# A change to a kernel

A Trainium2 kernel in raw Bass. Each change is traced through the code before it is run; then its result is given, and at the end why.

## The inputs

From the reference program:

~~~python
kernel_name = 'mk_decoder_postln_d2_seqx_r8_1349e8'
~~~

The reference program's inputs, by name, type and shape:

~~~text
x: float32 [4, 256, 256]
ctx_1024: float32 [4, 256, 128]
mask_BxS2_bf1: bool [4, 256]
L0_attn_weight_qkv: float32 [768, 256]
L0_attn_weight_out: float32 [256, 256]
L0_xattn_in_proj_w: float32 [256, 128]
L0_xattn_conv_w: float32 [256, 4]
L0_xattn_conv_b: float32 [256]
L0_xattn_x_proj_w: float32 [40, 256]
L0_xattn_dt_proj_w: float32 [256, 8]
L0_xattn_dt_proj_b: float32 [256]
L0_xattn_A_log: float32 [256, 16]
L0_xattn_D: float32 [256]
L0_ffn_Wr: float32 [256, 8]
L0_ffn_br: float32 [8]
L0_ffn_Wd: float32 [8, 256, 16]
L0_ffn_bd: float32 [8, 16]
L0_ffn_Wu: float32 [8, 16, 256]
L0_ffn_bu: float32 [8, 256]
L1_attn_Wq: float32 [256, 256]
L1_attn_Wk: float32 [256, 256]
L1_attn_Wv: float32 [256, 256]
L1_attn_Wo: float32 [256, 256]
L1_xattn_Wq: float32 [256, 2048]
L1_xattn_Wk: float32 [128, 1024]
L1_xattn_Wv: float32 [128, 1024]
L1_xattn_Wo: float32 [2048, 256]
L1_ffn_Wg: float32 [256, 8]
L1_ffn_W1: float32 [8, 256, 352]
L1_ffn_W3: float32 [8, 256, 352]
L1_ffn_W2: float32 [8, 352, 256]
L1_ffn_sw1: float32 [256, 352]
L1_ffn_sw3: float32 [256, 352]
L1_ffn_sw2: float32 [352, 256]
~~~

## The kernel

This version passes the check below. Parts that the changes do not touch are left out, as marked.

~~~python
from contextlib import ExitStack
import numpy as np
import concourse.bass as bass
from concourse import mybir
F32 = mybir.dt.float32
BF16 = mybir.dt.bfloat16
U32 = mybir.dt.uint32
U8 = mybir.dt.uint8
ALU = mybir.AluOpType
ACT = mybir.ActivationFunctionType
AX = mybir.AxisListType
P = 128
B, S, D = 4, 256, 256
T = B * S
NT = T // P
KD = D // P
HEADS, DH = 16, 16
CTX = 128
DI, DS, DC, DR = 256, 16, 4, 8
# ... lines 20 to 34 left out
    def inc(self, step=1):
        self.n += step
        _LAST[:] = [(self.sem, self.n)]
        return self.sem, step
    def nth(self, i, step=1):
        return self.sem, (i + 1) * step
# ... lines 41 to 43 left out
    def inc(self):
        _LAST[:] = [(self.sem, self.value)]
        return self.sem, 1
class Banks:
    def __init__(self, ctx, nc, name, n):
        self.banks = [ctx.enter_context(nc.psum_tensor(f"{name}{i}", [P, 512], F32)) for i in range(n)]
        self.filled = Signal(ctx, nc, f"{name}_filled")
        self.drained = [Signal(ctx, nc, f"{name}{i}_drained") for i in range(n)]
        self.table, self.used = {}, 0
    def take(self, pe, *use):
        i, k = self.used % len(self.banks), self.used // len(self.banks)
        assert use not in self.table
        self.table[use] = (i, k, self.used)
        self.used += 1
        if k:
            pe.wait_ge(self.drained[i].sem, k)
        return self.banks[i]
    def get(self, eng, *use):
        i, _, n = self.table[use]
        eng.wait_ge(*self.filled.nth(n))
        return self.banks[i]
    def full(self, *use):
        return self.filled.nth(self.table[use][2])
    def drain(self, *use):
        i, k, _ = self.table[use]
        return Drained(self.drained[i].sem, k + 1)
    def empty(self, *use):
        i, k, _ = self.table[use]
        return self.drained[i].sem, k + 1
class Engine:
    def __init__(self, eng):
        self.eng, self.passed = eng, {}
    def wait_ge(self, sem, value):
        if self.passed.get(id(sem), 0) < value:
            self.eng.wait_ge(sem, value)
            self.passed[id(sem)] = value
STEPS = {"ssm_front": 7, "attn0": 8, "ssm": DS + 7, "fold": 8, "moe0": 11, "attn1": 21, "xattn": 2 * (XH + 5) + 2,
         "route": 5, "shared": 5}
ORDER = """
# ... lines 83 to 113 left out
    attn1 3 2, xattn 2 1, attn1 3 2, xattn 2 2, route 0 1, attn1 3 1, xattn 2 1, route 0 1, xattn 2 2,
    attn1 3 1, xattn 2 2, attn1 3 1, xattn 2 1, route 0 1, xattn 2 2, attn1 3 1, xattn 2 1, route 0 1,
    xattn 2 3, xattn 3 3, route 1 1, xattn 3 4, route 1 1, xattn 3 17, route 1 1, xattn 3 13, route 1 2,
    route 2 1, xattn 3 3, route 2 1, xattn 3 4, route 2 1, shared 0 2, route 2 2, route 3 1, shared 0 1,
# ... lines 118 to 126 stand in the diff
        name, b, steps = entry.split()
        if (name, b) not in running:
            running[name, b] = stages[name](int(b))
        for _ in range(int(steps)):
            next(running[name, b])
    assert all(next(stage, None) is None for stage in running.values())
def decoder(nc, a, out):
    ctx = ExitStack()
    with ctx:
        def sb(name, shape, dt=F32):
            return ctx.enter_context(nc.sbuf_tensor(name, shape, dt))
# ... lines 138 to 141 left out
        ident = sb("ident", [P, P])
# ... lines 143 to 148 left out
        du = sb("du", [P, 2, B, S])
        silu_z = sb("silu_z", [P, 2, D])
        NBC = 4
        bc_all = sb("bc_all", [P, NBC, 2, S])
# ... lines 153 to 175 left out
        NB, NSTATE = 2, 3
        decay = sb("decay", [P, NB, 2, S])
        drive = sb("drive", [P, NB, 2, S])
        state = sb("state", [P, NSTATE, 2, S])
# ... lines 180 to 199 left out
        one, one_again = arena("arena_one", 13872)
        w_qk1 = one([KD, 2 * D])
        w_v1 = one([KD, D])
        w_o1 = one([KD, D])
        qk_rot = one([2, 4 * D])
        q_feat = one([4, S])
# ... lines 206 to 217 stand in the diff
        in_ssm, in_ssm_again = view_of(on_ssm, 3158)
        in_pt = in_ssm([DI])
        x_pt = in_ssm([2, 2 * DS + DR])
        dt_pt = in_ssm([DI])[2 * DS:2 * DS + DR, :]
# ... lines 222 to 224 left out
        bcd = in_ssm([T])[0:2 * DS + DR, :]
# ... lines 226 to 231 left out
        w_1 = one([E, KD, HID])
        w_3 = one([E, KD, HID])
        e_gate = one([3 * P])
        e_hid = one([2, 3 * P])
        ws_3 = e_hid.rearrange("p a b -> p (a b)")[:, 0:KD * HID].rearrange("p (k c) -> p k c", k=KD)
        ws_1 = one([KD, HID])
# ... lines 238 to 279 left out
        hs = state[:, :, :, :].rearrange("p n e s -> p n (e s)")
        ws_2 = decay[:, :, :, :].rearrange("p n e s -> p (n e s)")[:, 0:3 * D].rearrange("p (c d) -> p c d", c=3)
        x5_feat = bc_all[:, :, :, :].rearrange("p a b c -> p (a b c)").rearrange("p (k t) -> p k t", k=KD)
        xd_tok, xd_feat, oe = delta, du, u
# ... lines 284 to 289 stand in the diff
        psum = Banks(ctx, nc, "psum", 7)
        x_psum = psum
        o_psum = Banks(ctx, nc, "o_psum", 1)
        names = """ld_attn0 ld_ssm ld_const ld_moe0 ld_x ld_rope ld_attn1 ld_w13 ld_w2 ld_shared ld_route
            ld_ws2
            zeroed xd_scattered0 xd_scattered1 xd_scattered2 xd_scattered3 xd_loaded oe_stored oe_gathered0 oe_gathered1 oe_gathered2 oe_gathered3
            out_stored act_step dve_step
# ... lines 297 to 303 stand in the diff
            ox_used route_arg route_exp oh_ready slots_ready home_ready""".split()
        sg = {n: signal(n) for n in names}
        drive_rows = [signal(f"drive_rows{i}") for i in range(NBC)]
        seen_rows = [signal(f"seen_rows{i}") for i in range(NBC)]
# ... lines 308 to 323 stand in the diff
            if who == "T":
                return sg["y_added_pe"].nth(before * DS + n)
            return sg["y_added_" + NAMES[who]].nth(before * (DS - 1) + max(n - 1, 0))
        block = ctx.enter_context(nc.Block())
        loads = dict(ld_ssm=5, ld_attn0=3, ld_const=4, ld_x=1, ld_moe0=7, ld_mask=1, ld_ctx=1,
                     ld_rope=1, ld_attn1=3, ld_w13=2, ld_w2=1, ld_shared=2, ld_route=5, ld_ws2=1)
        def loaded(name):
            return sg[name].sem, 16 * loads[name]
# ... lines 332 to 335 left out
        def _(eng):
            pe = Engine(eng)
            mm, tr = nc.tensor.matmul, nc.tensor.transpose
            def turn(name, b, tiles, psum=psum):
                ps = psum.take(pe, name, b)
                for k in range(KD):
                    for h in range(2):
                        ins = tr(ps[:, k * S + h * P:k * S + h * P + P], tiles(h, k), ident[:, :])
                ins.then_inc(*psum.filled.inc())
            def project(name, b, feat, w):
                ps = psum.take(pe, name, b)
                for h in range(2):
                    for k in range(KD):
                        ins = mm(ps[:, h * D:(h + 1) * D], feat(h, k), w[:, k, :], start=(k == 0), stop=(k == KD - 1))
                ins.then_inc(*psum.filled.inc())
            def ssm_front(b):
                cols = slice(b * S, (b + 1) * S)
                pe.wait_ge(*loaded("ld_ssm"))
                ps = psum.take(pe, "xin", b)
                for et in range(2):
                    ins = mm(ps[:, et * S:(et + 1) * S], in_pt[:, et * P:(et + 1) * P], ctx_t[:, cols],
                             start=True, stop=True)
                ins.then_inc(*psum.filled.inc())
                yield
                yield
                ps = psum.take(pe, "bc", b)
                for et in range(2):
                    pe.wait_ge(*sg["u_ready"].nth(2 * b + et))
                    ins = mm(ps[0:2 * DS + DR, 0:S], x_pt[:, et, :], u[:, et, b, :], start=(et == 0), stop=(et == 1))
                ins.then_inc(*psum.filled.inc())
                yield
# ... lines 367 to 378 stand in the diff
                    ps = psum.take(pe, name, t)
                    for k in range(KD):
                        ins = mm(ps[:, 0:c1 - c0], x0_feat[:, k, t * P:(t + 1) * P], w_qkv[:, k, c0:c1],
                                 start=(k == 0), stop=(k == KD - 1))
                    ins.then_inc(*psum.filled.inc())
            def attn0(b):
                pe.wait_ge(*loaded("ld_attn0"))
# ... lines 386 to 390 left out
                pe.wait_ge(*loaded("ld_const"))
# ... lines 392 to 394 left out
                pe.wait_ge(*psum.empty("o0t", b))
                project("proj0", b, lambda h, k: xx_feat[:, k, h * P:(h + 1) * P], w_o0)
                yield
# ... lines 398 to 403 stand in the diff
                            pe.wait_ge(*loaded("ld_const"))
                        pe.wait_ge(*seen(b * DS + n))
                        mm(o_psum.banks[0][:, :], ident[:, :], state[:, (b * DS + n) % NSTATE, :, :].rearrange("p e s -> p (e s)"),
                           start=(n == 0), stop=(n == DS - 1)).then_inc(*sg["y_added_pe"].inc())
                    yield
                pe.wait_ge(*sg["y_ready"].nth(b))
                ps = psum.take(pe, "yt", b)
                for lt in range(2):
                    for et in range(2):
                        ins = tr(ps[:, lt * DI + et * P:lt * DI + (et + 1) * P], y_sum[:, et, lt * P:(lt + 1) * P],
                                 ident[:, :])
                ins.then_inc(*psum.filled.inc())
                yield
                yield
            def moe0(b):
                pe.wait_ge(*sg["x2_ready"].nth(2 * b + 1))
                pe.wait_ge(*loaded("ld_moe0"))
# ... lines 421 to 423 left out
                ps = psum.take(pe, "gate0", b)
                for h in range(2):
                    for k in range(KD):
                        ins = mm(ps[:, h * E:(h + 1) * E], x_feat[:, k, h * P:(h + 1) * P], w_r[:, k, :],
                                 start=(k == 0), stop=(k == KD - 1))
                ins.then_inc(*psum.filled.inc())
# ... lines 430 to 432 left out
                ins.then_inc(*psum.filled.inc())
# ... lines 434 to 441 left out
                ins.then_inc(*psum.filled.inc())
# ... lines 443 to 446 left out
                mm(ps[:, 0:S], spread[:, :], w_e_t[:, :], start=True, stop=True).then_inc(*psum.filled.inc())
# ... lines 448 to 454 left out
                ins.then_inc(*psum.filled.inc())
                yield
                yield
            def scores(b, g, j0):
# ... lines 459 to 466 left out
                for ps in pair:
                    mm(ps[:, 2 * P:3 * P], ident_bf[:, :], mask_qk[:, :], start=False,
                       stop=True).then_inc(*psum.filled.inc())
            def attn1(b):
                pe.wait_ge(*sg["x3_ready"].nth(2 * b + 1))
                pe.wait_ge(*loaded("ld_attn1"))
# ... lines 473 to 475 left out
                for h in range(2):
# ... lines 477 to 480 left out
                    ins.then_inc(*psum.filled.inc())
# ... lines 482 to 485 left out
                for name, c0 in (("q1t", 0), ("k1t", 2 * D)):
                    for m in range(2):
# ... lines 488 to 492 left out
                        ins.then_inc(*psum.filled.inc())
# ... lines 494 to 500 left out
                for g in range(4 + 2):
                    if g < 4:
                        scores(b, g, 0)
                    if 1 <= g < 5:
# ... lines 505 to 509 left out
                        ins.then_inc(*psum.filled.inc())
# ... lines 511 to 513 left out
                    if 1 <= g < 5:
                        c = g - 1
                        for i in range(2):
# ... lines 517 to 519 left out
                            ins.then_inc(*psum.filled.inc())
                    if g >= 2:
# ... lines 522 to 531 left out
                        ins.then_inc(*psum.filled.inc())
# ... lines 533 to 666 left out
            for e in range(E + 1):
# ... lines 668 to 676 left out
                if e:
# ... lines 678 to 682 left out
                    ins.then_inc(*psum.filled.inc())
        @block.vector
        def _(eng):
# ... lines 686 to 691 left out
            def norm_stats(b, get, k=0):
# ... lines 693 to 700 left out
                V.tensor_scalar(ln_var[:, k, :], ln_mv[:, k, :, 1], EPS, None,
                                ALU.add).then_inc(*sg["var_ready"].inc())
                norms[1][k] = norms[0]
                norms[0] += 1
            def norm_scale(b, done, k=0):
                v.wait_ge(*sg["rstd_ready"].nth(norms[1][k]))
                for h in range(2):
                    V.tensor_scalar(x_tok[:, 2 * b + h, :], ln_r[:, k, h, :], ln_mv[:, k, h, 0:1],
                                    ln_rs[:, k, h:h + 1], ALU.subtract, ALU.mult).then_inc(*done.inc())
                v.wait_ge(*last())
            def add_branch(b, name, *use):
                def get(k):
                    ps = psum.get(v, name, *use)
                    V.tensor_tensor(ln_r[:, k, :, :].rearrange("p a b -> p (a b)"), ps[:, :],
                                    T2(x_tok, b).rearrange("p a b -> p (a b)"),
                                    ALU.add).then_inc(*psum.drain(name, *use).inc())
                return get
            v.wait_ge(*loaded("ld_ssm"))
            v.wait_ge(*sg["a_exp"].nth(0))
            V.tensor_scalar(a_neg[:, :, :], ssm_p[:, :, 7:23], -1.0, None, ALU.mult).then_inc(*sg["a_ready"].inc())
            def ssm_front(b):
# ... lines 722 to 726 left out
                for j in range(DC):
                    for et in range(2):
                        o, src = tmp_a[:, et, :], x_pad[:, et, j:j + S]
                        if j == 0:
                            V.tensor_scalar(o, src, ssm_p[:, et, 0:1], ssm_p[:, et, 4:5],
                                            ALU.mult, ALU.add).then_inc(*sg["dve_step"].inc())
                        else:
                            V.scalar_tensor_tensor(o, src, ssm_p[:, et, j:j + 1], o, ALU.mult, ALU.add).then_inc(
# ... lines 735 to 741 left out
                for et in range(2):
                    V.tensor_scalar(xb[:, et, :], ps[:, et * S:(et + 1) * S], ssm_p[:, et, 5:6], 0.0,
                                    ALU.add, ALU.max).then_inc(*(psum.drain("dp", b) if et else sg["dve_step"]).inc())
# ... lines 745 to 756 left out
            def attn0(b):
# ... lines 758 to 788 left out
                v.wait_ge(*loaded("ld_x"))
# ... lines 790 to 793 left out
            def ssm(b):
                v.wait_ge(*sg["delta_ready"].nth(b))
                v.wait_ge(*sg["decay_clear"].nth(0))
                y = o_psum.banks[0][:, :].rearrange("p (e s) -> p e s", e=2) if ADD[b] == "T" else y_sum
                for i in range(DS + 3):
                    k = b * DS + i
                    if i >= 4 and ADD[b] == "D":
                        k = b * DS + i - 3
                        v.wait_ge(*seen(k))
                        if i == 4:
                            v.wait_ge(*seen(k - 1))
                            if b:
                                v.wait_ge(*psum.full("yt", b - 1))
                        else:
                            v.wait_ge(*added(k - 1))
# ... lines 809 to 821 stand in the diff
                        v.wait_ge(*sg["decay_ready"].nth(2 * k + 1))
# ... lines 823 to 839 stand in the diff
                    v.wait_ge(*psum.full("yt", b - 1))
                for et in range(2):
                    V.scalar_tensor_tensor(y_sum[:, et, :], u[:, et, b, :], ssm_p[:, et, 6:7], y[:, et, :],
                                           ALU.mult, ALU.add).then_inc(*sg["dve_step"].inc())
                v.wait_ge(*last())
                v.wait_ge(*sg["silu_z_ready"].nth(b))
                V.tensor_tensor(y_sum[:, :, :], y_sum[:, :, :], silu_z[:, :, :], ALU.mult).then_inc(
# ... lines 847 to 853 left out
            def first_of_max(g, score, hit, stat, rev, n, signal=None):
                shape = list(g.shape)
                lk(V.tensor_reduce(stat, g, AX.X, ALU.max))
                lk(V.tensor_tensor(hit, g, stat.unsqueeze(2).broadcast_to(shape), ALU.is_equal))
                lk(V.tensor_tensor(score, hit, rev.unsqueeze(1).broadcast_to(shape), ALU.mult))
                lk(V.tensor_reduce(stat, score, AX.X, ALU.max))
                lk(V.tensor_tensor(hit, score, stat.unsqueeze(2).broadcast_to(shape), ALU.is_equal), signal)
            def moe0(b):
                v.wait_ge(*loaded("ld_moe0"))
                v.wait_ge(*loaded("ld_const"))
                G = [g8[:, i, :, :] for i in range(10)]
                stat = small[:, 8:10]
                if b:
                    v.wait_ge(*psum.full("wt0", b - 1))
# ... lines 868 to 894 left out
                lk(V.tensor_tensor(h_w[:, :], h_relu[:, :], ps[:, 0:S], ALU.mult), psum.drain("spread0", b))
# ... lines 896 to 901 left out
            def attn1(b):
                yield
                v.wait_ge(*loaded("ld_rope"))
                for h in range(2):
# ... lines 906 to 910 left out
                    if b and not h:
                        v.wait_ge(*psum.full("k1t", b - 1, 1))
                        v.wait_ge(*psum.full("ptb", b - 1, 3, 1))
                    if not b and not h:
                        v.wait_ge(*psum.full("v0", NT - 1))
                    V.tensor_tensor(dst[:, :, :, 0], ps[:, :, :, 0], cos, ALU.mult).then_inc(*sg["dve_step"].inc())
                    V.tensor_tensor(dst[:, :, :, 1], ps[:, :, :, 1], cos, ALU.mult).then_inc(*sg["dve_step"].inc())
                    V.tensor_tensor(tb[:, :, :, 0], ps[:, :, :, 1], nsin, ALU.mult).then_inc(*sg["dve_step"].inc())
                    lk(V.tensor_tensor(tb[:, :, :, 1], ps[:, :, :, 0], sin, ALU.mult), psum.drain("qk1", b, h))
# ... lines 920 to 938 left out
                for h in range(2):
                    ps = psum.get(v, "on1", b, h)[:, :].rearrange("p (h c) -> p h c", h=HEADS)
                    if b and not h:
                        v.wait_ge(*psum.full("o1t", b - 1))
# ... lines 943 to 955 left out
            def xattn(b):
                if not b:
                    v.wait_ge(*loaded("ld_mask"))
# ... lines 959 to 962 left out
                for i in range(XH + 5):
# ... lines 964 to 969 left out
                    if 1 <= i < XH + 1:
# ... lines 971 to 973 left out
                        if h >= NX:
                            v.wait_ge(*x_psum.full("pxt", b, h - NX))
# ... lines 976 to 981 left out
                def get(k):
                    ps = o_psum.get(v, "ox", b)
                    V.scalar_tensor_tensor(ln_r[:, k, :, :].rearrange("p a b -> p (a b)"), ps[:, :],
                                           mask_any[:, b:b + 1], T2(x_tok, b).rearrange("p a b -> p (a b)"),
                                           ALU.mult, ALU.add).then_inc(*o_psum.drain("ox", b).inc())
# ... lines 987 to 989 left out
            def route(b):
# ... lines 991 to 996 left out
                v.wait_ge(*loaded("ld_route"))
# ... lines 998 to 1030 left out
            def shared(hf):
                for c, (_, m) in enumerate(HC):
                    v.wait_ge(*x_psum.empty("sh1", hf, c))
                    ps = x_psum.get(v, "sh3", hf, c)
                    V.tensor_tensor(hs[0:m, c, :], hs[0:m, c, :], ps[0:m, :], ALU.mult).then_inc(
                        *x_psum.drain("sh3", hf, c).inc())
                    yield
                for t in range(0, 4, 2):
# ... lines 1039 to 1042 left out
                    V.tensor_tensor(xt, xt, ps[:, :], ALU.add).then_inc(*psum.drain("sh2", hf, t).inc())
# ... lines 1044 to 1050 left out
            for e in range(E):
                ps = psum.get(v, "e3", e)
                v.wait_ge(*psum.empty("e1", e))
                if e >= 2:
                    v.wait_ge(*psum.full("e2", e - 2))
                V.tensor_tensor(e_hid[:, e % 2, 0:2 * P], e_gate[:, 0:2 * P], ps[:, 0:2 * P], ALU.mult).then_inc(
                    *sg["dve_step"].inc())
                V.tensor_tensor(e_hid[0:96, e % 2, 2 * P:3 * P], e_gate[0:96, 2 * P:3 * P], ps[0:96, 2 * P:3 * P],
                                     ALU.mult).then_inc(*psum.drain("e3", e).inc())
            for b in range(B + 1):
                if b < B:
                    def get(k):
                        v.wait_ge(*sg[f"oe_gathered{b}"].nth(1, 16))
                        for h in range(2):
                            t = 2 * b + h
                            V.scalar_tensor_tensor(ln_r[:, k, h, :], og[:, t, :], gate[:, t:t + 1], x_tok[:, t, :],
                                                   ALU.mult, ALU.add).then_inc(*sg["dve_step"].inc())
# ... lines 1068 to 1071 left out
        def _(eng):
            act = Engine(eng)
            A = nc.scalar.activation
            def copy(dst, src, signal=None):
                return A(dst, src, ACT.Copy).then_inc(*(signal or sg["act_step"]).inc())
            def drain(dst, name, *use, cut=512, ring=psum):
                ps = ring.get(act, name, *use)
                src = ps[:, 0:cut]
                if len(dst.shape) == 3:
                    src = src.rearrange("p (a b) -> p a b", a=dst.shape[1])
                elif len(dst.shape) == 4:
                    src = src.rearrange("p (a b c) -> p a b c", a=dst.shape[1], b=dst.shape[2])
                return copy(dst, src, ring.drain(name, *use))
            act.wait_ge(*loaded("ld_ssm"))
            A(ssm_p[:, :, 7:23], ssm_p[:, :, 7:23], ACT.Exp).then_inc(*sg["a_exp"].inc())
            act.wait_ge(*sg["pads_clear"].nth(0))
            def ssm_front(b):
                if b:
                    act.wait_ge(*sg["conv_ready"].nth(2 * b - 1))
                drain(x_pad[:, :, DC - 1:], "xin", b)
                yield
                for et in range(2):
# ... lines 1094 to 1102 stand in the diff
                ps = psum.get(act, "dp", b)
                for et in range(2):
                    A(tmp_a[:, et, :], ps[:, et * S:(et + 1) * S], ACT.Abs, bias=ssm_p[:, et, 5:6]).then_inc(
                        *sg["size_ready"].inc())
# ... lines 1107 to 1116 stand in the diff
                    for t in qkv0_steps[b][i]:
                        drain(qkv[:, t, 0:512], "qk0", t)
                        drain(qkv[:, t, 512:768], "v0", t, cut=256)
                    if i == 2:
                        act.wait_ge(*sg["s0_arg"].nth(b))
                        A(s0[:, :, :, 0:b + 1], s0[:, :, :, 0:b + 1], ACT.Exp,
                          scale=float(DH) ** -0.5).then_inc(*sg["s0_exp"].inc())
                    yield
                if b:
                    act.wait_ge(*psum.full("proj0", b - 1))
# ... lines 1127 to 1129 left out
                if b == B - 1:
                    act.wait_ge(*sg["x1_ready"].nth(NT - 1))
                    nc.scalar.dma_start(ctx_tok, a["ctx_tok"]).then_inc(*sg["ld_ctx"].inc(16))
                    nc.scalar.dma_start(mask_raw, a["mask"].partition_broadcast(P)).then_inc(*sg["ld_mask"].inc(16))
                yield
            def ssm(b):
                act.wait_ge(*sg["a_ready"].nth(0))
                act.wait_ge(*sg["decay_clear"].nth(0))
# ... lines 1138 to 1146 stand in the diff
                    yield
                if b:
                    act.wait_ge(*sg["y_ready"].nth(b - 1))
                act.wait_ge(*sg["x1_ready"].nth(2 * b + 1))
                A(silu_z[:, :, :], T2(x_tok, b), ACT.Silu).then_inc(*sg["silu_z_ready"].inc())
                for _ in range(5):
                    yield
            def moe0(b):
# ... lines 1155 to 1157 left out
                A(g8[:, 1, :, :], g8[:, 0, :, :], ACT.Exp).then_inc(*sg["gate_exp"].inc())
                ps = psum.get(act, "hid0", b)
                A(h_relu[:, :], ps[:, 0:S], ACT.Relu, bias=b_d[:, 0:1]).then_inc(*psum.drain("hid0", b).inc())
                for _ in range(STEPS["moe0"] - 1):
                    yield
            def shifted_exp(b, g, j):
                act.wait_ge(*sg["max_ready"].nth(HEADS * b + 4 * g + j))
                ps = psum.get(act, "s1", b, 4 * g + j)
                A(p_qk[:, g % 2, j, :], ps[:, 0:P], ACT.Exp,
                  bias=neg_max[:, g % 2, j:j + 1]).then_inc(*sg["act_step"].inc())
                A(p_qk[:, g % 2, 4 + 2 * j:6 + 2 * j, :].rearrange("p a b -> p (a b)"), ps[:, P:3 * P], ACT.Exp,
                  bias=neg_max[:, g % 2, 4 + j:5 + j]).then_inc(*psum.drain("s1", b, 4 * g + j).inc())
            def attn1(b):
                act.wait_ge(*psum.full("hid0", b))
                drain(x_feat[:, :, :], "x3t", b)
                yield
                ps = psum.get(act, "v1", b)
                act.wait_ge(*sg["ones_ready"].nth(0))
                if b:
                    act.wait_ge(*psum.full("ov1", b - 1, 3))
                for h in range(2):
                    A(v_aug[:, h, :, 0:DH], ps[:, h * D:(h + 1) * D].rearrange("p (h d) -> p h d", h=HEADS),
                      ACT.Copy).then_inc(*(psum.drain("v1", b) if h else sg["act_step"]).inc())
                yield
                for m in range(2):
                    ps = psum.get(act, "q1t", b, m)
                    A(q_feat[:, 2 * m:2 * m + 2, :], ps[:, :].rearrange("p (k s) -> p k s", k=2), ACT.Copy,
                      scale=float(DH) ** -0.5).then_inc(*psum.drain("q1t", b, m).inc())
# ... lines 1186 to 1189 left out
                for g in range(4 + 2):
                    if 1 <= g < 5:
                        c = g - 1
                        if c >= 2:
                            act.wait_ge(*psum.full("ov1", b, c - 2))
# ... lines 1195 to 1201 stand in the diff
                            act.wait_ge(*psum.full("ptb", b, g - 2, 1))
                        shifted_exp(b, g, 0)
                        shifted_exp(b, g, 1)
                    yield
# ... lines 1206 to 1211 left out
                    if g >= 2:
                        drain(o_heads[:, g - 2, :], "ov1", b, g - 2, cut=S)
# ... lines 1214 to 1219 left out
            def fold(_):
                for h in range(XH):
                    ps = x_psum.get(act, "fold", h)
                    copy(m_q[:, h, :, :].rearrange("p a b -> p (a b)"), ps[:, 0:D])
                    copy(m_o[:, h, :], ps[:, D:2 * D], x_psum.drain("fold", h))
                    if h % 2:
                        yield
            def xattn(b):
                drain(xx_feat[:, :, :], "x4t", b, ring=x_psum)
                yield
                for i in range(XH + 5):
                    if 4 <= i < XH + 4:
# ... lines 1232 to 1234 left out
                        drain(ox_feat[:, h % 2, :], "pvx", b, h, cut=S, ring=x_psum)
                    yield
                    if 2 <= i < XH + 2:
# ... lines 1238 to 1240 left out
                        for qt in range(2):
                            A(px[:, j, qt, :], px[:, j, qt, :], ACT.Copy,
                              scale=x_inv[:, j, qt:qt + 1]).then_inc(*sg["pn_ready"].inc())
                    if 3 <= i < XH + 3:
                        h = i - 3
                        if h >= 2:
                            act.wait_ge(*x_psum.full("pvx", b, h - 2))
                        drain(px_t[:, h % 2, :, :], "pxt", b, h, ring=x_psum)
                    if i < XH:
                        if i >= 2:
                            act.wait_ge(*x_psum.full("sx", b, i - 2))
                        drain(qx_feat[:, i % 2, :], "qx", b, i, cut=S, ring=x_psum)
# ... lines 1253 to 1261 left out
            def route(b):
# ... lines 1263 to 1265 left out
                A(r8[:, 1, :, :], r8[:, 0, :, :], ACT.Exp).then_inc(*sg["route_exp"].inc())
                for _ in range(4):
                    yield
            def shared(hf):
                act.wait_ge(*sg["y_ready"].nth(B - 1))
                for c, (_, m) in enumerate(HC):
                    ps = x_psum.get(act, "sh1", hf, c)
                    if hf:
                        act.wait_ge(*psum.full("sh2", 0, 2))
                    A(hs[0:m, c, :], ps[0:m, :], ACT.Silu).then_inc(*x_psum.drain("sh1", hf, c).inc())
# ... lines 1276 to 1280 left out
            def expert_out(e):
                drain(oe[:, e, :], "e2", e, cut=D)
            for e in range(E):
# ... lines 1284 to 1286 left out
                A(e_gate[:, 0:2 * P], ps[:, 0:2 * P], ACT.Silu).then_inc(*sg["act_step"].inc())
                A(e_gate[0:96, 2 * P:3 * P], ps[0:96, 2 * P:3 * P], ACT.Silu).then_inc(*psum.drain("e1", e).inc())
# ... lines 1289 to 1292 left out
        def _(eng):
            pool = Engine(eng)
            G = nc.gpsimd
            G.memset(x_pad[:, :, 0:DC - 1], 0.0).then_inc(*sg["pool_step"].inc())
            G.memset(half_neg[:, :], -0.5).then_inc(*sg["pool_step"].inc())
            G.memset(small[:, :], 0.0).then_inc(*sg["pads_clear"].inc())
            pool.wait_ge(*last())
            G.memset(qk_rot.rearrange("p h (g z) -> p (h g) z", z=2 * DH)[:, :, DH:], 0.0).then_inc(
                *sg["pads_zeroed"].inc())
            norms = [0]
            def root(k=0):
# ... lines 1304 to 1306 left out
                G.tensor_tensor(ln_rs[:, k, :], ln_var[:, k, :], half_neg[:, :], ALU.pow).then_inc(
                    *sg["rstd_ready"].inc())
            G.memset(decay[:, :, :, 0:1], 0.0).then_inc(*sg["decay_clear"].inc())
            def ssm_front(b):
# ... lines 1311 to 1313 left out
                G.tensor_tensor(du[:, :, b, :], delta[:, :, b, :], u[:, :, b, :], ALU.mult).then_inc(
                    *sg["delta_ready"].inc())
# ... lines 1316 to 1320 left out
                root(1)
                yield
                yield
            def ssm(b):
# ... lines 1325 to 1344 stand in the diff
                        if i == 4:
                            pool.wait_ge(*seen(k - 1))
                            if b:
                                pool.wait_ge(*psum.full("yt", b - 1))
                        else:
                            pool.wait_ge(*added(k - 1))
                        G.tensor_tensor(y_sum[:, :, :],
                                        state[:, (k - 1) % NSTATE, :, :] if i == 4 else y_sum[:, :, :],
                                        state[:, k % NSTATE, :, :], ALU.add).then_inc(*sg["y_added_pool"].inc())
# ... lines 1354 to 1365 left out
            def attn1(b):
                if not b:
                    pool.wait_ge(*psum.full("v0", NT - 1))
                    G.memset(v_aug[:, :, :, DH:], 0.0).then_inc(*sg["pool_step"].inc())
                    pool.wait_ge(*last())
                    G.memset(v_aug[:, :, :, DH:DH + 1], 1.0).then_inc(*sg["ones_ready"].inc())
# ... lines 1372 to 1411 left out
        def _(eng):
            sp = Engine(eng)
            def load(dst, src, name):
                eng.dma_start(dst, src).then_inc(*sg[name].inc(16))
# ... lines 1416 to 1418 left out
            load(x_pt, a["x_pt"], "ld_ssm")
            load(dt_pt, a["dt_pt"], "ld_ssm")
# ... lines 1421 to 1423 left out
            load(ident[:, :], a["ident"], "ld_const")
            load(ident_bf[:, :], a["ident_bf"], "ld_const")
            load(mask_qk[:, :], a["mask_qk"], "ld_const")
            load(eid_rev[:, :], a["eid_rev"], "ld_const")
            load(x_tok[:, :, :], a["x"], "ld_x")
            load(w_r[:, :, :], a["w_r"], "ld_moe0")
            load(b_r[:, :], a["b_r"].partition_broadcast(P), "ld_moe0")
            load(w_d[:, :, :], a["w_d"], "ld_moe0")
            load(b_d[:, :], a["b_d"], "ld_moe0")
            load(w_u[:, :], a["w_u"], "ld_moe0")
# ... lines 1434 to 1441 stand in the diff
                              a["wx_q"][:, heads, :].rearrange("p h (k d) -> p (h k) d", k=KD)).then_inc(
                                  *fold_loaded[i].inc(16))
                eng.dma_start(wx_k[:, i, :], a["wx_k"][:, i, :]).then_inc(*fold_loaded[i].inc(16))
# ... lines 1445 to 1464 stand in the diff
            load(w_o1, a["w_o1"], "ld_attn1")
            for i in range(XKV):
                load_fold(i)
# ... lines 1468 to 1471 left out
            sp.wait_ge(*sg["x3_ready"].nth(NT - 1))
# ... lines 1473 to 1477 left out
            sp.wait_ge(*sg["x4_ready"].nth(2 * B - 1))
# ... lines 1479 to 1483 left out
            sp.wait_ge(*o_psum.empty("ox", B - 1))
            sp.wait_ge(*sg["x5_ready"].nth(2 * B - 1))
            load(w_2, a["w_2"], "ld_w2")
            for b in range(B):
                sp.wait_ge(*sg[f"xd_scattered{b}"].nth(1, 16))
            load(xd_tok, xd_dram[0:T, :].rearrange("(e p) d -> p e d", p=P), "xd_loaded")
            for e in range(E):
                sp.wait_ge(*psum.empty("e2", e))
                load(oe_dram[e * P:(e + 1) * P, :], oe[:, e, :], "oe_stored")
            for t in range(NT):
                sp.wait_ge(*sg["final_ready"].nth(t))
                load(out[t * P:(t + 1) * P, :], x_tok[:, t, :], "out_stored")
            sp.wait_ge(*sg["out_stored"].nth(NT - 1, 16))
# ... lines 1497 to 1516 left out
def kernel(**inputs):
# ... lines 1518 to 1529 left out
    arrays = dict(
# ... lines 1531 to 1534 left out
        x_pt=tiles(np.concatenate([xp[DR:], xp[:DR]], 0).T),
        dt_pt=w["L0_xattn_dt_proj_w"].T,
# ... lines 1537 to 1562 left out
~~~

## The check

Each version is built for the chip and then run in the instruction-level simulator with its race detector on. The run must end, and the outputs must be finite and agree with the reference within bounds. A version can fail by a data race, a semaphore race, a deadlock, NaN or inf, wrong values, a read of memory that it has not written, or a refusal by the build. The simulator fills memory that was never written with NaN and refuses most reads of bytes that still belong to an earlier tile.

## Change 1, to the kernel above

~~~diff
--- before.py
+++ after.py
@@ -118,9 +118,8 @@
     route 3 2, shared 0 2, shared 1 1, route 3 2, shared 1 4
 """
 NAMES = {"D": "dve", "P": "pool", "T": "pe"}
-DRIVE = "DDDD"
-SEEN = "DDDD"
-ADD = "TPPP"
+FORM = "PSSS"
+ADD = "PPPP"
 def run_layers(**stages):
     running = {}
     for entry in ORDER.split(","):
@@ -206,12 +205,14 @@
         k_feat = one([4, S])
         neg_max = one([2, 8])
         o_den = one([2, HEADS])
+        b_tok_one = one([2, DS])
         on_qkv0 = one([4096])
         on_ssm = one([3158])
         in_qkv0, in_qkv0_again = view_of(on_qkv0, 4096)
         x0_feat = in_qkv0([KD, T])
         w_qkv = in_qkv0([KD, 3 * D])
         in_qkv0_again()
+        b_tok_zero = on_qkv0[:, 3584:3584 + 2 * DS].rearrange("p (t n) -> p t n", t=2)
         p_qk = in_qkv0([2, 12, P])
         v_aug = in_qkv0([2, HEADS, 32])
         rot_b = p_qk[:, 0, 0:4, :].rearrange("p a b -> p (a b)")
@@ -284,6 +285,11 @@
         xd_tok = xd_tok[:, :, :, :].rearrange("p a b c -> p (a b c)").rearrange("p (e d) -> p e d", e=E)
         xd_feat = xd_feat[:, :, :, :].rearrange("p a b c -> p (a b c)").rearrange("p (k t) -> p k t", k=KD)
         oe = oe[:, :, :, :].rearrange("p a b c -> p (a b c)").rearrange("p (e d) -> p e d", e=E)
+        b_tok = [b_tok_zero, b_tok_one]
+        du_tok = [drive[:, i, :, :] for i in range(2)]
+        diag = bc_all[:, 0:2, 0, :].rearrange("p n (t s) -> p n t s", t=2)
+        def bcd_of(b):
+            return bcd[:, b * S:(b + 1) * S]
         bc_dram = nc.dram_tensor("bc_dram", (2, DS, B, S), F32).ap()
         xd_dram = nc.dram_tensor("xd_dram", (2 * T, D), F32).ap()
         oe_dram = nc.dram_tensor("oe_dram", (T, D), F32).ap()
@@ -297,7 +303,7 @@
             pool_step pads_clear final_ready u_ready conv_ready size_ready softplus_ready softplus_t
             softplus_w softplus_ln
             delta_ready a_ready a_exp s0_arg s0_exp o0_ready decay_ready decay_used
-            bc_stored0 bc_stored1 bc_stored2 bc_stored3 ld_mask ld_ctx driven_dve driven_pool seen_dve seen_pool y_added_dve y_added_pool y_added_pe
+            bc_stored0 bc_stored1 bc_stored2 bc_stored3 ld_mask ld_ctx driven_dve seen_dve y_added_dve y_added_pool y_added_pe diag_ready c_row_ready
             silu_z_ready
             y_ready x1_ready x2_ready x3_ready x4_ready x5_ready var_ready rstd_ready gate_arg gate_exp
             w_ready qk_ready pads_zeroed max_ready ones_ready decay_clear xinv_ready sexp_ready pn_ready
@@ -308,16 +314,24 @@
         fold_loaded = [signal(f"fold_loaded{i}") for i in range(XKV)]
         def bc_rows(b):
             return bc_dram[:, :, b, :].rearrange("j n s -> (j n) s")
+        def b_row(k):
+            return k - DS * sum(f != "S" for f in FORM[:k // DS])
+        def c_row(k):
+            return k - DS * FORM[:k // DS].count("P")
         def drive_row(k):
-            return drive_rows[k % NBC].nth(k // NBC, 16)
+            return drive_rows[b_row(k) % NBC].nth(b_row(k) // NBC, 16)
         def seen_row(k):
-            return seen_rows[k % NBC].nth(k // NBC, 16)
+            return seen_rows[c_row(k) % NBC].nth(c_row(k) // NBC, 16)
         def driven(k):
-            who = DRIVE[k // DS]
-            return sg["driven_" + NAMES[who]].nth(k - DS * sum(x != who for x in DRIVE[:k // DS]))
+            if FORM[k // DS] != "S":
+                return psum.full("drive", k // DS, k % DS)
+            return sg["driven_dve"].nth(b_row(k))
+        def scanned(k):
+            if FORM[k // DS] != "S":
+                return psum.empty("drive", k // DS, k % DS)
+            return sg["decay_used"].nth(b_row(k))
         def seen(k):
-            who = SEEN[k // DS]
-            return sg["seen_" + NAMES[who]].nth(k - DS * sum(x != who for x in SEEN[:k // DS]))
+            return sg["seen_dve"].nth(k)
         def added(k):
             b, n, who = k // DS, k % DS, ADD[k // DS]
             before = sum(x == who for x in ADD[:b])
@@ -367,12 +381,28 @@
                 pe.wait_ge(*psum.empty("bc", b))
                 ps = psum.take(pe, "dp", b)
                 for et in range(2):
-                    ins = mm(ps[:, et * S:(et + 1) * S], dt_pt[:, et * P:(et + 1) * P], bcd[2 * DS:2 * DS + DR, cols],
+                    ins = mm(ps[:, et * S:(et + 1) * S], dt_pt[:, et * P:(et + 1) * P], bcd_of(b)[2 * DS:2 * DS + DR, :],
                              start=True, stop=True)
                 ins.then_inc(*psum.filled.inc())
                 yield
-                yield
-                yield
+                if FORM[b] != "S":
+                    ps = psum.take(pe, "b_tok", b)
+                    for tt in range(2):
+                        for et in range(2):
+                            ins = mm(ps[:, tt * DS:(tt + 1) * DS], u[:, et, b, tt * P:(tt + 1) * P],
+                                     x_pt[:, et, 0:DS], start=(et == 0), stop=(et == 1))
+                    ins.then_inc(*psum.filled.inc())
+                yield
+                yield
+                if FORM[b] != "S":
+                    pe.wait_ge(*loaded("ld_const"))
+                    pe.wait_ge(*sg["delta_ready"].nth(b))
+                    ps = psum.take(pe, "du_tok", b)
+                    for tt in range(2):
+                        for et in range(2):
+                            ins = tr(ps[:, tt * DI + et * P:tt * DI + (et + 1) * P], du[:, et, b, tt * P:(tt + 1) * P],
+                                     ident[:, :])
+                    ins.then_inc(*psum.filled.inc())
                 yield
             def qkv0(t):
                 for name, c0, c1 in (("qk0", 0, 512), ("v0", 512, 768)):
@@ -398,6 +428,29 @@
                 yield
             def ssm(b):
                 for i in range(DS + 5):
+                    if FORM[b] != "S" and i < DS:
+                        n = i
+                        if n == 0:
+                            pe.wait_ge(*psum.empty("du_tok", b))
+                            pe.wait_ge(*psum.empty("bc", b))
+                            pe.wait_ge(*loaded("ld_const"))
+                        pe.wait_ge(*sg["diag_ready"].nth(2 * (b * DS + n) + 1))
+                        ps = psum.take(pe, "drive", b, n)
+                        for et in range(2):
+                            for tt in range(2):
+                                ins = mm(ps[:, et * S + tt * P:et * S + (tt + 1) * P],
+                                         du_tok[b][:, tt, et * P:(et + 1) * P], diag[:, n % 2, tt, :],
+                                         start=True, stop=True)
+                        ins.then_inc(*psum.filled.inc())
+                    if FORM[b] == "P" and i % 2 == 0 and 2 <= i <= DS:
+                        n = i - 2
+                        if n:
+                            pe.wait_ge(*seen(b * DS + n - 1))
+                        for m in range(2):
+                            ins = mm(o_psum.banks[0][:, m * S:(m + 1) * S],
+                                     ident[0:2 * DS, DS + n + m:DS + n + m + 1].broadcast_to([2 * DS, P]),
+                                     bcd_of(b)[0:2 * DS, :], start=True, stop=True)
+                        ins.then_inc(*sg["c_row_ready"].inc())
                     if ADD[b] == "T" and 3 <= i < DS + 3:
                         n = i - 3
                         if n == 0:
@@ -809,13 +862,13 @@
                         V.tensor_tensor(y_sum[:, :, :],
                                         state[:, (k - 1) % NSTATE, :, :] if i == 4 else y_sum[:, :, :],
                                         state[:, k % NSTATE, :, :], ALU.add).then_inc(*sg["y_added_dve"].inc())
-                    if i < DS and DRIVE[b] == "D":
+                    if i < DS and FORM[b] == "S":
                         k = b * DS + i
                         v.wait_ge(*drive_row(k))
                         if k >= NB:
-                            v.wait_ge(*sg["decay_used"].nth(k - NB))
+                            v.wait_ge(*scanned(k - NB))
                         V.tensor_tensor(drive[:, k % NB, :, :], du[:, :, b, :],
-                                        bc_all[:, k % NBC, 0, :].unsqueeze(1).broadcast_to([P, 2, S]),
+                                        bc_all[:, b_row(k) % NBC, 0, :].unsqueeze(1).broadcast_to([P, 2, S]),
                                         ALU.mult).then_inc(*sg["driven_dve"].inc())
                     if 1 <= i <= DS:
                         k = b * DS + i - 1
@@ -823,17 +876,26 @@
                         v.wait_ge(*driven(k))
                         if k >= NSTATE:
                             v.wait_ge(*added(k - NSTATE))
+                        by_pe = FORM[b] != "S"
+                        driven_by = (psum.get(v, "drive", b, k % DS)[:, :] if by_pe else
+                                     drive[:, k % NB, :, :].rearrange("p e s -> p (e s)"))
                         V.tensor_tensor_scan(state[:, k % NSTATE, :, :].rearrange("p e s -> p (e s)"),
-                                             decay[:, k % NB, :, :].rearrange("p e s -> p (e s)"),
-                                             drive[:, k % NB, :, :].rearrange("p e s -> p (e s)"),
-                                             0.0, ALU.mult, ALU.add).then_inc(*sg["decay_used"].inc())
-                    if 2 <= i < DS + 2 and SEEN[b] == "D":
+                                             decay[:, k % NB, :, :].rearrange("p e s -> p (e s)"), driven_by,
+                                             0.0, ALU.mult, ALU.add).then_inc(
+                                                 *(psum.drain("drive", b, k % DS) if by_pe else sg["decay_used"]).inc())
+                    if 2 <= i < DS + 2:
                         k = b * DS + i - 2
-                        v.wait_ge(*seen_row(k))
-                        v.wait_ge(*sg["decay_used"].nth(k))
+                        n = k % DS
+                        if FORM[b] == "P":
+                            v.wait_ge(*sg["c_row_ready"].nth(k // 2))
+                            row = o_psum.banks[0][:, n % 2 * S:(n % 2 + 1) * S]
+                        else:
+                            v.wait_ge(*seen_row(k))
+                            row = bc_all[:, c_row(k) % NBC, 1, :]
+                        v.wait_ge(*scanned(k))
                         V.tensor_tensor(state[:, k % NSTATE, :, :], state[:, k % NSTATE, :, :],
-                                        bc_all[:, k % NBC, 1, :].unsqueeze(1).broadcast_to([P, 2, S]),
-                                        ALU.mult).then_inc(*sg["seen_dve"].inc())
+                                        row.unsqueeze(1).broadcast_to([P, 2, S]), ALU.mult).then_inc(
+                                            *sg["seen_dve"].inc())
                     yield
                 v.wait_ge(*added(b * DS + DS - 1))
                 if b and ADD[b] == "T":
@@ -1094,9 +1156,9 @@
                     act.wait_ge(*sg["conv_ready"].nth(2 * b + et))
                     A(u[:, et, b, :], tmp_a[:, et, :], ACT.Silu).then_inc(*sg["u_ready"].inc())
                 yield
-                copy(bcd[:, b * S:(b + 1) * S], psum.get(act, "bc", b)[0:2 * DS + DR, 0:S], psum.drain("bc", b))
-                yield
-                if b:
+                copy(bcd_of(b), psum.get(act, "bc", b)[0:2 * DS + DR, 0:S], psum.drain("bc", b))
+                yield
+                if b and FORM[b] != "P":
                     act.wait_ge(*psum.empty("bc", b))
                     nc.scalar.dma_start(bc_rows(b), bcd[0:2 * DS, b * S:(b + 1) * S]).then_inc(
                         *sg[f"bc_stored{b}"].inc(16))
@@ -1107,10 +1169,14 @@
                 act.wait_ge(*last())
                 A(tmp_b, tmp_a, ACT.Exp, scale=-1.0).then_inc(*sg["softplus_t"].inc())
                 yield
+                if FORM[b] != "S":
+                    drain(b_tok[b], "b_tok", b, cut=2 * DS)
                 yield
                 act.wait_ge(*sg["softplus_w"].nth(b))
                 A(du[:, :, b, :], tmp_a, ACT.Ln).then_inc(*sg["softplus_ln"].inc())
                 yield
+                if FORM[b] != "S":
+                    drain(du_tok[b], "du_tok", b)
                 yield
             def attn0(b):
                 for i in range(4):
@@ -1138,9 +1204,20 @@
                 act.wait_ge(*sg["delta_ready"].nth(b))
                 for n in range(DS + 2):
                     k = b * DS + n
+                    if n < DS and FORM[b] != "S":
+                        if n == 0:
+                            act.wait_ge(*loaded("ld_const"))
+                            act.wait_ge(*psum.empty("b_tok", b))
+                        if n >= 2:
+                            act.wait_ge(*psum.full("drive", b, n - 2))
+                        elif b:
+                            act.wait_ge(*psum.full("drive", b - 1, DS - 2 + n))
+                        for tt in range(2):
+                            A(diag[:, n % 2, tt, :], ident[:, :], ACT.Copy,
+                              scale=b_tok[b][:, tt, n:n + 1]).then_inc(*sg["diag_ready"].inc())
                     if n < DS:
                         if k >= NB:
-                            act.wait_ge(*sg["decay_used"].nth(k - NB))
+                            act.wait_ge(*scanned(k - NB))
                         for et in range(2):
                             A(decay[:, k % NB, et, 1:], delta[:, et, b, 1:], ACT.Exp,
                               scale=a_neg[:, et, n:n + 1]).then_inc(*sg["decay_ready"].inc())
@@ -1195,7 +1272,8 @@
                         if not b and not c:
                             act.wait_ge(*sg["delta_ready"].nth(B - 1))
                             for i in range(B):
-                                act.wait_ge(*sg[f"bc_stored{i}"].nth(0, 16))
+                                if FORM[i] != "P":
+                                    act.wait_ge(*sg[f"bc_stored{i}"].nth(0, 16))
                         drain(p_t0[:, c % 2, :, 0:P], "pta", b, c)
                     if g < 4:
                         if g >= 2:
@@ -1325,20 +1403,6 @@
                 pool.wait_ge(*sg["delta_ready"].nth(b))
                 for i in range(DS + 3):
                     k = b * DS + i
-                    if i < DS and DRIVE[b] == "P":
-                        pool.wait_ge(*drive_row(k))
-                        if k >= NB:
-                            pool.wait_ge(*sg["decay_used"].nth(k - NB))
-                        G.tensor_tensor(drive[:, k % NB, :, :], du[:, :, b, :],
-                                        bc_all[:, k % NBC, 0, :].unsqueeze(1).broadcast_to([P, 2, S]),
-                                        ALU.mult).then_inc(*sg["driven_pool"].inc())
-                    if 2 <= i < DS + 2 and SEEN[b] == "P":
-                        k = b * DS + i - 2
-                        pool.wait_ge(*seen_row(k))
-                        pool.wait_ge(*sg["decay_used"].nth(k))
-                        G.tensor_tensor(state[:, k % NSTATE, :, :], state[:, k % NSTATE, :, :],
-                                        bc_all[:, k % NBC, 1, :].unsqueeze(1).broadcast_to([P, 2, S]),
-                                        ALU.mult).then_inc(*sg["seen_pool"].inc())
                     if i >= 4 and ADD[b] == "P":
                         k = b * DS + i - 3
                         pool.wait_ge(*seen(k))
@@ -1434,8 +1498,9 @@
             load(b_u[:, :], a["b_u"], "ld_moe0")
             load(spread[:, :], a["spread"], "ld_moe0")
             load(rope[:, :, :, :], a["rope"], "ld_rope")
-            sp.wait_ge(*psum.empty("bc", 0))
-            load(bc_rows(0), bcd[0:2 * DS, 0:S], "bc_stored0")
+            if FORM[0] != "P":
+                sp.wait_ge(*psum.empty("bc", 0))
+                load(bc_rows(0), bcd[0:2 * DS, 0:S], "bc_stored0")
             def load_fold(i):
                 heads, rows = slice(2 * i, 2 * i + 2), slice(2 * i * XD, 2 * (i + 1) * XD)
                 eng.dma_start(m_q[:, heads, :, :].rearrange("p h k d -> p (h k) d"),
@@ -1445,20 +1510,26 @@
                 eng.dma_start(wx_v[:, i, :], a["wx_v"][:, i, :]).then_inc(*fold_loaded[i].inc(16))
                 eng.dma_start(m_o[:, heads, :], a["wx_o"][:, heads, :]).then_inc(*fold_loaded[i].inc(16))
             def load_bc(b):
+                if FORM[b] == "P":
+                    return
                 sp.wait_ge(*sg[f"bc_stored{b}"].nth(0, 16))
+                if FORM[b] == "S" and b and FORM[b - 1] != "S":
+                    sp.wait_ge(*driven(b * DS - 1))
                 for n in range(DS + 2):
-                    if n < DS:
+                    if n < DS and FORM[b] == "S":
                         k = b * DS + n
-                        if k >= NBC:
+                        r = b_row(k)
+                        if r >= NBC:
                             sp.wait_ge(*driven(k - NBC))
-                        eng.dma_start(bc_all[:, k % NBC, 0, :], bc_dram[0, n, b, :].partition_broadcast(P)).then_inc(
-                            *drive_rows[k % NBC].inc(16))
+                        eng.dma_start(bc_all[:, r % NBC, 0, :], bc_dram[0, n, b, :].partition_broadcast(P)).then_inc(
+                            *drive_rows[r % NBC].inc(16))
                     if n >= 2:
                         k = b * DS + n - 2
-                        if k >= NBC:
+                        r = c_row(k)
+                        if r >= NBC:
                             sp.wait_ge(*seen(k - NBC))
-                        eng.dma_start(bc_all[:, k % NBC, 1, :], bc_dram[1, n - 2, b, :].partition_broadcast(P)).then_inc(
-                            *seen_rows[k % NBC].inc(16))
+                        eng.dma_start(bc_all[:, r % NBC, 1, :], bc_dram[1, n - 2, b, :].partition_broadcast(P)).then_inc(
+                            *seen_rows[r % NBC].inc(16))
             load_bc(0)
             load(w_qk1, a["w_qk1"], "ld_attn1")
             load(w_v1, a["w_v1"], "ld_attn1")
~~~

### Trace

1. Hunks in order.
 - `FORM = "PSSS"`, `ADD = "PPPP"` replace DRIVE/SEEN/ADD.
 - Arena: `b_tok_one`; `b_tok_zero` is laid over `on_qkv0[3584:3616]`.
 - Aliases: `du_tok` on `drive`, `diag` on `bc_all[:, 0:2, 0, :]`, `bcd_of`.
 - Signals: `driven_pool` and `seen_pool` go; `diag_ready` and `c_row_ready` come.
 - Index helpers: `b_row`, `c_row`, `driven`, `scanned`, `seen`.
 - PE front: `b_tok` and `du_tok` takes. PE ssm: `drive` matmuls, C rows into `o_psum.banks[0]`.
 - DVE: drive product only for S, scan from PSUM, seen product from PSUM or rows.
 - ACT: `b_tok`/`du_tok` drains, `diag` copies, `scanned` wait, guarded `bc_stored`.
 - Pool: drive and seen branches removed.
 - SP: guarded store for batch 0, `load_bc` reindexed.

2. Space. The printed arena pieces are w_qk1 1024, w_v1 512, w_o1 512, qk_rot 2048, q_feat 1024, k_feat 1024, neg_max 16, o_den 32, b_tok_one 32, on_qkv0 4096, on_ssm 3158. The sum is 13478 against 13872. The growth is 32 elements. Pieces in left-out lines cannot be added.

3. Does `b_tok_zero` land on live data? `x0_feat` takes 2*1024 = 2048 and `w_qkv` takes 2*768 = 1536, so they end at 3584; the 32 elements start exactly there. In the second view `p_qk` takes 3072 and `v_aug` runs 3072..4096, over `b_tok_zero`. Pool's memset of `v_aug` is in `attn1(0)`. Pool's own `ssm(0)` waits `seen(15)` at i=18, which follows scan 15, drive matmul 15 and the diag copy 15 that reads `b_tok`. Batch 0's attention needs that output, so the memset comes later in the common order; the order table's early lines are left out.

4. Stage lengths. PE ssm_front yields: xin 1, 2, bc 3, dp 4, b_tok 5, 6, du_tok 7. That equals `STEPS` 7. ACT drains `b_tok` just before its fifth yield and `du_tok` before its last, in the same steps. PE's step 7 wait on `delta_ready` needs ACT's Ln one step earlier and Pool's product, all inside the front.

5. Values of `b_tok`. Stationary `u[:, et, b, tt*P..]` is [e, 128 t] and moving `x_pt[:, et, 0:16]` is [e, 16]; the host order puts `xp[DR:]` first, so columns 0..15 are B. Each tt group finishes before the next `start`, so clearing the bank's bits loses no sum. The drain has cut 32 and a=2, giving [P, 2, 16]. `u_ready` was waited for in the bc stage.

6. Values of drive. `du_tok` column tt*256 + et*128 + e holds du[e, t]. `diag[:, n%2, tt, :]` is ident scaled by `b_tok[:, tt, n]`. The product at column et*256 + tt*128 is du*B[n, t], the former drive. All four matmuls have K=128 and stay in one bank at disjoint columns.

7. `diag` ordering. PE waits `diag_ready.nth(2n+1)`: value 2 at n=0, 16 at n=7, 32 at n=15, and ACT increments twice per n. ACT at n=2 waits `psum.full("drive", 0, 0)` before rewriting slot 0; at n=15 it waits for 13. For n=0 and n=1 no earlier writer of `bc_all` is printed. ACT reading its own `b_tok` is closed by `act.wait_ge(*psum.empty("b_tok", b))`.

8. Can a row DMA of batch 1 overwrite `diag`? Rows r=0 and r=1 go to half 0 of slots 0 and 1 without a reuse wait, since r < 4. The line `sp.wait_ge(*driven(b * DS - 1))` waits for the fill of drive 15, the last reader. Half 1 of `bc_all` is unused in batch 0. For k=20, r=4: `driven(16)` is `driven_dve` value 1 and `seen(16)` is value 17, both right.

9. Does DVE overwrite `du_tok[0]` too soon? At k=16 it writes `drive[:, 0]` and, besides `drive_row(16)`, waits only `scanned(14)`. However, DVE itself earlier passed `driven(15)` and the fill wait for scan 15, so matmul 15 had finished reading. Closed.

10. Scan and decay. ACT's `scanned(k-NB)` for k=2 is the drain of drive 0; for k=17 it is drive 15's drain; for k=18 it is `decay_used` value 1 since b_row(16)=0. The scan's operands are SBUF decay and one PSUM tensor, so the limit of one PSUM tensor input holds. The state rewrite at k=3 waits `added(0)`, Pool's first addition, which reads states 0 and 1.

11. C rows. At i=2, 4, ..., 16, n=0, 2, ..., 14. Stationary is ident[0:32, 16+n+m] broadcast, one-hot at partition 16+n+m, maximum 31; the result is the C row on all 128 partitions. The zero step lies along the free dimension, and both operands start at partition 0. The second `start=True` clears bits, not the first half's data.

12. C row timing. DVE waits `c_row_ready.nth(k // 2)`: 1 for k=0,1 and 8 for k=14,15. PE before n=2 waits `seen(1)` and before n=14 waits `seen(13)`, so neither half is overwritten while read, and no PE write meets a DVE read in that bank. `bcd` is covered by `psum.empty("bc", b)` at i=0. The later "ox" take has no wait of its own, but PE has passed `y_ready` of batch 0 by then.

13. Does a cycle arise in ssm(0)? PE at i needs seen(i-3), made by DVE at i-1, whose scan there needs drive i-2. ACT at n needs drive n-2 and scan n-2 (DVE step n-1). DVE at i needs `added(i-4)`: Pool makes it at its own step i-1, or step 4 for the first. At i=4, `added(0)` comes from Pool's i=4, needing seen(1) from DVE step 3. All point backwards or to an independent engine. The ring of 7 banks gains 16 takes in ssm(0), each drained one step later; a tight interleaving in the left-out ORDER lines cannot be excluded.

14. Pool addition for batch 0. It writes `y_sum` from state 0 and 1, waits `seen(k-1)` and `seen(k)`, then chains on `added(k-1)`. DVE takes `y = y_sum` and waits `added(15)`, value 15, which matches 15 additions. Any alias of `y_sum` is in left-out lines.

15. Removed waits. SP formerly passed `load_bc(0)`, with waits up to seen(11), before loading w_qk1, w_v1, w_o1 and the fold weights. Now `load_bc(0)` returns at once and these loads run early. w_qk1, w_v1 and w_o1 have separate ranges in the first arena layout. The storage of `m_q`, `wx_k`, `wx_v` and `m_o` is not printed, so no overlap can be claimed. Nothing printed waits on `bc_stored0`: ACT's loop tests `FORM[i] != "P"`. Batch 0's `bcd` reads by PE end before `y_ready(0)`, ahead of attn1's writes into that region.

16. Weighing. No printed line shows a fault. The riskiest new access is the row DMA over `diag`, closed by `sp.wait_ge(*driven(b * DS - 1))`; next is the C row bank, closed by `seen(b * DS + n - 1)`. What remains is early fold loading over unseen aliases, and the bank ring. The forecast is a pass.

Verdict before the run: it passes the check (chance of passing: 75 in 100).

### Result

The version passed the check.

## Why change 1 passed

A near version failed with a data race:

~~~text
PsumBankConflict: PSUM bank conflict (core 0): DVE READ(o_psum0) and the earlier PE WRITE(o_psum0) both use PSUM bank 7, partitions 0-31, and nothing orders them: the earlier instruction is PE instruction #36 and engine DVE is only synchronized with PE instructions through #31.
Prior Instruction I-101 :  PE Matmult out=[dt.float32@o_psum0_set+256:[[512, 128], [1, 256]]] in=[dt.float32@arena_one_set+12454:[[13872, 32], [1, 256]], dt.float32@ident_set+17:[[128, 32], [0, 128]]] start_tensor_calc=True stop_tensor_calc=True tile_size=(32, 128) tile_position=(0, 0)  update:S[c_row_ready]++1
[cut]
~~~

From that version to this one:

~~~diff
--- before.py
+++ after.py
@@ -443,11 +443,13 @@
                                          start=True, stop=True)
                         ins.then_inc(*psum.filled.inc())
-                    if FORM[b] == "P" and 1 <= i <= DS:
-                        n = i - 1
-                        if n >= 2:
-                            pe.wait_ge(*seen(b * DS + n - 2))
-                        mm(o_psum.banks[0][:, n % 2 * S:(n % 2 + 1) * S],
-                           ident[0:2 * DS, DS + n:DS + n + 1].broadcast_to([2 * DS, P]),
-                           bcd_of(b)[0:2 * DS, :], start=True, stop=True).then_inc(*sg["c_row_ready"].inc())
+                    if FORM[b] == "P" and i % 2 == 0 and 2 <= i <= DS:
+                        n = i - 2
+                        if n:
+                            pe.wait_ge(*seen(b * DS + n - 1))
+                        for m in range(2):
+                            ins = mm(o_psum.banks[0][:, m * S:(m + 1) * S],
+                                     ident[0:2 * DS, DS + n + m:DS + n + m + 1].broadcast_to([2 * DS, P]),
+                                     bcd_of(b)[0:2 * DS, :], start=True, stop=True)
+                        ins.then_inc(*sg["c_row_ready"].inc())
                     if ADD[b] == "T" and 3 <= i < DS + 3:
                         n = i - 3
@@ -886,5 +888,5 @@
                         n = k % DS
                         if FORM[b] == "P":
-                            v.wait_ge(*sg["c_row_ready"].nth(k))
+                            v.wait_ge(*sg["c_row_ready"].nth(k // 2))
                             row = o_psum.banks[0][:, n % 2 * S:(n % 2 + 1) * S]
                         else:
~~~

The place most easily broken is `o_psum.banks[0]`, where PE writes both halves of one bank and DVE reads one half at a time. The Trainium skill's PSUM page states the rule: two engines must be kept apart by bank and quadrant, not by address, and disjoint columns still collide.

PE writes rows n and n+1 together and increments `c_row_ready` once, on the second matmul. The matmul page says that matmuls complete in program order, so this covers both. DVE waits for `c_row_ready.nth(k // 2)`: value 1 for rows 0 and 1, value 8 for rows 14 and 15. Before the next pair, `pe.wait_ge(*seen(b * DS + n - 1))` holds PE until both rows are read.

The near version wrote one row per step and waited only when `n >= 2`, for `seen(b * DS + n - 2)`. Its message names the PE write at `o_psum0_set+256` with stationary `ident_set+17`, so row 1. The DVE read is likely that of row 0, admitted by `c_row_ready` value 1. DVE was synchronized with PE only through #31, while the write is #36. The halves differ, but the bank is the same. The per-half waits ordered reuse of addresses, not of the bank.

On a chip. No chip run of this version is shown, and a pass in the simulator leaves that open.

The trace in hindsight. The forecast was right. Step 12 decided it: values 1 and 8 for the pairs, `seen(1)` before n=2 and `seen(13)` before n=14 recount correctly, and it concludes at bank level. Step 16 ranks the row DMA over `diag` above this bank; the near run shows that the bank was the place that broke.

The message also supports step 2: `bcd` starts at 12454, and 12454 + 1024 = 13478. The pass settles, for the checker, the doubts about early fold loads (step 15), the seven-bank ring (step 13) and the `y_sum` alias (step 14). Steps 3, 13, 14 and 15 rested on left-out lines.

To carry over. When rows are double-buffered in the two halves of one PSUM bank, check that every PE write is ordered against every DVE read of the whole bank. Waits that protect only the half being reused leave a bank conflict.
